# A change to a kernel

A Trainium2 kernel in Tile for eight cores. Each change is traced through the code before it is run; then its result is given, and at the end why.

## The inputs

From the reference program:

~~~python
kernel_name = 'mk_adj_preln_d2_adj_128_656e69'
~~~

The reference program's inputs, by name, type and shape, before any split over the cores:

~~~text
x: bfloat16 [16, 1024, 128]
adj: bfloat16 [16, 1024, 1024]
nodemask: bfloat16 [16, 1024]
L0_gnn_weight: bfloat16 [4, 128, 128]
L0_gnn_w_ih: bfloat16 [4, 384, 128]
L0_gnn_w_hh: bfloat16 [4, 384, 128]
L0_gnn_b_ih: bfloat16 [4, 384]
L0_gnn_b_hh: bfloat16 [4, 384]
L1_gnn_W: bfloat16 [4, 128, 128]
L1_gnn_b: bfloat16 [4, 128]
L1_gnn_gamma: bfloat16 [4, 128]
L1_gnn_beta: bfloat16 [4, 128]
~~~

## The kernel

This version passes the check below.

~~~python
from concourse import mybir
from concourse.libnrt import (
    PhysicalAddress,
    get_dma_mask_from_physical,
    logical_to_physical_core_id,
)
BF = mybir.dt.bfloat16
F32 = mybir.dt.float32
ACT = mybir.ActivationFunctionType
ALU = mybir.AluOpType
EPS = 1e-5
NTOT = 16384.0
def input_shard_spec():
    c = ("core_a", "core_b", "hbm")
    return {"x": (c, None, None), "adj": (c, None, None), "nodemask": (c, None)}
def kernel(tc, ins, outs):
    nc = tc.nc
    out = outs[0]
    x, adj, nodemask = ins["x"], ins["adj"], ins["nodemask"]
    v, s_, pe, gp, sp = nc.vector, nc.scalar, nc.tensor, nc.gpsimd, nc.sync
    with (
        tc.sbuf_pool(name="const", bufs=1) as cp,
        tc.sbuf_pool(name="work", bufs=2) as wp,
        tc.sbuf_pool(name="state", bufs=4) as hp,
        tc.tile_pool(name="dram", bufs=1, space=mybir_dram()) as dp,
        tc.psum_pool(name="psA", bufs=2) as psA,
        tc.psum_pool(name="psG", bufs=1) as psG,
        tc.psum_pool(name="psT", bufs=2) as psT,
    ):
        E = mybir.EngineType
        xs = [cp.tile([128, 8, 128], BF, name=f"x{b}") for b in range(2)]
        xr = [cp.tile([128, 8, 128], BF, name=f"xr{b}") for b in range(2)]
        A = [cp.tile([128, 8, 1024], BF, name=f"A{b}") for b in range(2)]
        AT = [cp.tile([128, 8, 1024], BF, name=f"AT{b}") for b in range(2)]
        wn = [cp.tile([128, 3, 128], BF, name=f"wn{j}") for j in range(2)]
        w0n = cp.tile([128, 128], BF, name="w0n")
        rows = cp.tile([36, 128], BF, name="rows")
        wT = {nm: cp.tile([128, 4, 384], BF, name=f"{nm}T") for nm in ("w_ih", "w_hh")}
        W0T = cp.tile([128, 4, 128], BF, name="W0T")
        W1 = cp.tile([128, 4, 128], BF, name="W1")
        bbc = cp.tile([128, 384], BF, name="bbc")
        maskb = cp.tile([128, 2, 1024], BF, name="maskb")
        def load_x(b):
            for h in range(2):
                sp.dma_start(
                    out=xs[b][:, h * 4 : h * 4 + 4, :],
                    in_=x[b, h * 512 : (h + 1) * 512, :].rearrange("(p k) c -> p k c", k=4),
                )
        def load_A(b, hf, k):
            sp.dma_start(
                out=A[b][:, k : k + 4, hf * 512 : (hf + 1) * 512],
                in_=adj[b, k * 128 : (k + 4) * 128, hf * 512 : (hf + 1) * 512].rearrange("(p k) n -> p k n", k=4),
            )
        def load_AT(i):
            sp.dma_start(out=AT[i // 8][:, i % 8, :],
                         in_=adj[i // 8, :, (i % 8) * 128 : (i % 8 + 1) * 128], transpose=True)
        with tc.manual_schedule(engines={E.SP}):
            load_x(0)
            load_A(0, 0, 0)
            sp.dma_start(out=wn[0][:], in_=ins["L0_gnn_w_ih"][0].rearrange("(p g) d -> p g d", g=3))
            sp.dma_start(out=w0n[:], in_=ins["L0_gnn_weight"][0])
            load_A(0, 1, 0)
            load_A(0, 0, 4)
            sp.dma_start(out=wn[1][:], in_=ins["L0_gnn_w_hh"][0].rearrange("(p g) d -> p g d", g=3))
            load_x(1)
            load_A(0, 1, 4)
            for hf in range(2):
                for k in (0, 4):
                    load_A(1, hf, k)
        ident = cp.tile([128, 128], BF, name="ident")
        identf = cp.tile([128, 128], F32, name="identf")
        ones = cp.tile([128, 128], F32, name="ones")
        negsq = cp.tile([128, 128], F32, name="negsq")
        gp.memset(ones[:], 1.0)
        gp.affine_select(out=identf[:], in_=ones[:], compare_op=ALU.is_equal, fill=0.0, base=0,
                         pattern=[[-1, 128]], channel_multiplier=1)
        gp.dma_start(out=rows[0:12, :], in_=ins["L0_gnn_b_ih"][:, :].rearrange("l (g p) -> (l g) p", p=128))
        gp.dma_start(out=rows[12:24, :], in_=ins["L0_gnn_b_hh"][:, :].rearrange("l (g p) -> (l g) p", p=128))
        gp.dma_start(out=rows[24:28, :], in_=ins["L1_gnn_gamma"][:, :])
        gp.dma_start(out=rows[28:32, :], in_=ins["L1_gnn_beta"][:, :])
        gp.dma_start(out=rows[32:36, :], in_=ins["L1_gnn_b"][:, :])
        mhalf = cp.tile([128, 4], F32, name="mhalf")
        gp.memset(mhalf[:], -0.5)
        epsT = cp.tile([128, 1], F32, name="epsT")
        v.memset(epsT[:], EPS)
        dummy = cp.tile([128, 1], F32, name="dummy")
        dummy2 = cp.tile([128, 1], F32, name="dummy2")
        al = [cp.tile([128, 8, 14 if i == 3 else 8], F32, name=f"al{i}") for i in range(4)]
        gp.memset(al[3][:], 0.0)
        hNt = [[cp.tile([128, 8, 132], BF, name=f"hN{b}{j}") for j in range(2)] for b in range(2)]
        for b in range(2):
            for j in range(2):
                gp.memset(hNt[b][j][:, :, 128:129], 1.0)
        def gq(q):
            return A[q // 2][:].rearrange("p k n -> p (k n)")[:, (q % 2) * 3584 : (q % 2 + 1) * 3584].rearrange(
                "p (r e) -> p r e", r=7
            )
        class LN:
            def __init__(self, src, dst4, use_sqrt, ndve, late=False, ks=range(4)):
                self.late = late
                self.ks, self.sl = ks, slice(ks[0], ks[-1] + 1)
                self.src, self.dst, self.use_sqrt, self.nact = src, dst4, use_sqrt, 4 - ndve
                self.mv = wp.tile([128, 4, 2], F32, name="lnmv")
                self.st = wp.tile([128, 4, 6], F32, name="lnst")
                self.rs = wp.tile([128, 4], F32, name="lnrs")
                self.nm = wp.tile([128, 4], F32, name="lnnm")
            def bn(self, ks):
                for k in ks:
                    v.bn_stats(out=self.st[:, k, :], in_=self.src(k))
            def stats(self):
                self.bn(self.ks)
                self.aggr()
            def aggr(self):
                for k in self.ks:
                    v.bn_aggr(out=self.mv[:, k, :], in_=self.st[:, k, :])
                if not self.late:
                    self.stats2()
            def stats2(self):
                sl = self.sl
                if self.use_sqrt:
                    self.sd = wp.tile([128, 4], F32, name="lnsd")
                    s_.activation(self.sd[:, sl], self.mv[:, sl, 1], ACT.Sqrt, bias=epsT[:])
                else:
                    v.tensor_scalar(self.rs[:, sl], self.mv[:, sl, 1], EPS, None, ALU.add)
                    gp.tensor_tensor(self.rs[:, sl], self.rs[:, sl], mhalf[:, sl], ALU.pow)
            def scale(self):
                sl = self.sl
                if self.use_sqrt:
                    v.reciprocal(self.rs[:, sl], self.sd[:, sl])
                v.scalar_tensor_tensor(out=self.nm[:, sl], in0=self.mv[:, sl, 0], scalar=-1.0, in1=self.rs[:, sl],
                                       op0=ALU.mult, op1=ALU.mult)
            def apply(self, ks=None):
                rs, nm, na = self.rs, self.nm, self.nact
                for k in ks or self.ks:
                    if k < na:
                        s_.activation(self.dst[:, k, :], self.src(k), ACT.Relu, bias=nm[:, k : k + 1], scale=rs[:, k : k + 1])
                        continue
                    v.tensor_scalar(self.dst[:, k, :], self.src(k), rs[:, k : k + 1], nm[:, k : k + 1], ALU.mult, ALU.add)
                    if k % 2 == 1:
                        v.tensor_scalar(self.dst[:, k - 1 : k + 1, :], self.dst[:, k - 1 : k + 1, :], 0.0, None, ALU.max)
        def a_mm(p, lhs, rhs, hf, ks):
            for k in ks:
                pe.matmul(p[:], lhs[:, k, 0:128], rhs[:, k, hf * 512 : (hf + 1) * 512], start=(k == 0), stop=(k == 7))
        hT = [None, None]
        hNd = [None, None]
        cols = cp.tile([128, 36], F32, name="cols")
        brz = cp.tile([128, 12], F32, name="brz")
        nb = cp.tile([128, 384], BF, name="nb")
        weff = cp.tile([128, 4, 384], BF, name="weff")
        hz = [cp.tile([128, 1024], BF, name=f"hz{b}") for b in range(2)]
        nz = [cp.tile([128, 1024], BF, name=f"nz{b}") for b in range(2)]
        hmT = [cp.tile([128, 1024], BF, name=f"hmT{b}") for b in range(2)]
        hN = [hNt[0][0], hNt[1][0]]
        xT = cp.tile([128, 512], BF, name="xT")
        hzx = cp.tile([128, 512], BF, name="hzx")
        degc = cp.tile([128, 16], F32, name="degc")
        degb = cp.tile([128, 2048], F32, name="degb")
        def make_weff(l):
            p = psT.tile([128, 512], F32, name="pt")
            pe.matmul(p[:, 0:384], W0T[:, l, :], wT["w_ih"][:, l, :], start=True, stop=True)
            s_.copy(weff[:, l, :], p[:, 0:384])
        def input_ln(b, ndve):
            hNd[b] = hp.tile([128, 8, 128], BF, name=f"hNd{b}", bufs=2)
            return [LN(lambda k, h=h: xs[b][:, h * 4 + k, :], hNd[b][:, h * 4 : h * 4 + 4, :], b == 0, ndve[h])
                    for h in range(2)]
        def input_T(b, h, evac):
            p = psT.tile([128, 512], F32, name="pt")
            for kk in range(4):
                pe.matmul(p[:, kk * 128 : (kk + 1) * 128], hNd[b][:, h * 4 + kk, :], ident[:], start=True, stop=True)
            evac(hT[b][:, h * 512 : (h + 1) * 512], p[:])
        def weights0(j):
            nm = ("w_ih", "w_hh")[j]
            p = psG.tile([128, 512], F32, name=("pr", "pz")[j])
            for g in range(3):
                pe.matmul(p[:, g * 128 : (g + 1) * 128], wn[j][:, g, :], ident[:], start=True, stop=True)
            if j == 0:
                pe.matmul(p[:, 384:512], w0n[:], ident[:], start=True, stop=True)
                s_.copy(W0T[:, 0, :], p[:, 384:512])
            s_.copy(wT[nm][:, 0, :].rearrange("d (p g) -> d g p", g=3),
                    p[:, 0:384].rearrange("d (g p) -> d g p", g=3))
        def biases():
            if True:
                pc = psT.tile([128, 512], F32, name="pt")
                pe.matmul(pc[:, 0:36], rows[:], ident[0:36, 0:36], start=True, stop=True)
                s_.copy(cols[:], pc[:, 0:36])
                v.tensor_add(brz[:], cols[:, 0:12], cols[:, 12:24])
        def load_w(dst, nm):
            sp.dma_start(out=dst[:, 1:4, :].rearrange("d l g -> d (l g)"),
                         in_=ins[nm][1:4].rearrange("l g d -> (l g) d"), transpose=True)
        class Gate:
            def __init__(self, b, l, hf, mT, hnew, hNnew):
                self.b, self.l, self.hf, self.mT, self.hnew, self.hNnew = b, l, hf, mT, hnew, hNnew
                self.sl = slice(hf * 512, (hf + 1) * 512)
                self.h = hT[b]
            def mm(self, wi_first=False):
                self.wi_first = wi_first
                self.mm_a()
                self.mm_b()
            def mm_a(self):
                wi, wh = weff[:, self.l, :], wT["w_hh"][:, self.l, :]
                mT = self.mT
                hv = self.h[:, self.sl]
                if self.l == 3:
                    hv = hv.rearrange("c (k p) -> c p k", k=4)
                self.pr = psG.tile([128, 512], F32, name="pr")
                self.pz = psG.tile([128, 512], F32, name="pz")
                if self.hf == 1 and self.b == 1 and self.l == 3:
                    self.px = psA.tile([128, 512], F32, name="pa")
                    self.ph = psA.tile([128, 512], F32, name="pa")
                elif self.hf == 0:
                    self.px = psG.tile([128, 512], F32, name="px")
                    self.ph = psG.tile([128, 512], F32, name="ph")
                else:
                    self.px = psT.tile([128, 512], F32, name="pt")
                    self.ph = psT.tile([128, 512], F32, name="pt")
                if self.wi_first:
                    pe.matmul(self.pr[:], wi[:, 0:128], mT[:], start=True, stop=False)
                    pe.matmul(self.px[:], wi[:, 256:384], mT[:], start=True, stop=True)
                    pe.matmul(self.pr[:], wh[:, 0:128], hv, start=False, stop=True)
                    pe.matmul(self.ph[:], wh[:, 256:384], hv, start=True, stop=True)
                    self.hv = hv
                    return
                pe.matmul(self.pr[:], wh[:, 0:128], hv, start=True, stop=False)
                pe.matmul(self.pr[:], wi[:, 0:128], mT[:], start=False, stop=True)
                pe.matmul(self.ph[:], wh[:, 256:384], hv, start=True, stop=True)
                pe.matmul(self.px[:], wi[:, 256:384], mT[:], start=True, stop=True)
                self.hv = hv
            def mm_b(self):
                wi, wh = weff[:, self.l, :], wT["w_hh"][:, self.l, :]
                pe.matmul(self.pz[:], wh[:, 128:256], self.hv, start=True, stop=False)
                pe.matmul(self.pz[:], wi[:, 128:256], self.mT[:], start=False, stop=True)
            def r(self):
                l = self.l
                self.rt = wp.tile([128, 512], BF, name="r")
                s_.activation(self.rt[:], self.pr[:], ACT.Sigmoid, bias=brz[:, l * 3 : l * 3 + 1])
            def t(self, split=False):
                l = self.l
                self.tt = wp.tile([128, 512], F32, name="t")
                v.scalar_tensor_tensor(out=self.tt[:], in0=self.ph[:], scalar=cols[:, 12 + l * 3 + 2 : 12 + l * 3 + 3],
                                       in1=self.rt[:], op0=ALU.add, op1=ALU.mult)
                if not split:
                    self.t2()
            def t2(self):
                v.tensor_add(self.tt[:], self.tt[:], self.px[:])
            def z(self):
                l = self.l
                self.zt = wp.tile([128, 512], BF, name="z")
                s_.activation(self.zt[:], self.pz[:], ACT.Sigmoid, bias=brz[:, l * 3 + 1 : l * 3 + 2])
            def n(self):
                l = self.l
                self.nt = wp.tile([128, 512], BF, name="n")
                s_.activation(self.nt[:], self.tt[:], ACT.Tanh, bias=cols[:, l * 3 + 2 : l * 3 + 3])
            def blend(self):
                b, sl, n, hf = self.b, self.sl, self.nt, self.hf
                d = wp.tile([128, 512], BF, name="d")
                v.tensor_sub(d[:], self.h[:, sl], n[:])
                v.tensor_mul(d[:], self.zt[:], d[:])
                v.tensor_add(self.hnew[:, sl], n[:], d[:])
                sp.dma_start(out=self.hNnew[:, hf * 4 : hf * 4 + 4, :], in_=self.hnew[:, sl], transpose=True)
            def pre_zm(self, e):
                self.zm = wp.tile([128, 512], BF, name="zm")
                e.tensor_tensor(self.zm[:], self.zt[:], maskb[:, self.b, self.sl], ALU.mult)
            def pre_hz(self, e):
                nat = lambda t: t.rearrange("c (p k) -> c p k", k=4)
                e.tensor_tensor(nat(hz[self.b][:, self.sl]), self.h[:, self.sl].rearrange("c (k p) -> c p k", k=4),
                                nat(self.zm[:]), ALU.mult)
            def pre_cm(self, e):
                self.c = wp.tile([128, 512], BF, name="cm")
                e.tensor_tensor(self.c[:], maskb[:, self.b, self.sl], self.zm[:], ALU.subtract)
            def pre(self):
                self.pre_zm(v)
                self.pre_hz(gp)
                self.pre_cm(v)
            def post(self):
                v.tensor_mul(nz[self.b][:, self.sl], self.nt[:], self.c[:])
        def bnd_x(b, hf):
            p = psT.tile([128, 512], F32, name="pt")
            pe.matmul(p[:], ident[:], xr[b][:, hf * 4 : hf * 4 + 4, :].rearrange("p k c -> p (k c)"), start=True, stop=False)
            return p
        def bnd_T(b, hf, p=None, parts=(range(4),), mid=None):
            lead = (b, hf) == (0, 0)
            if lead:
                p = psT.tile([128, 512], F32, name="pt")
            else:
                p = p or bnd_x(b, hf)
            for src in (hzx if lead else hz[b], nz[b]):
                if src is nz[b] and mid is not None:
                    mid()
                for kk in range(4):
                    k = hf * 4 + kk
                    pe.matmul(p[:, kk * 128 : (kk + 1) * 128], src[:, k * 128 : (k + 1) * 128], ident[:],
                              start=(lead and src is hzx and kk == 0), stop=(src is nz[b] and kk == 3))
            r = [LN(lambda k: p[:, k * 128 : (k + 1) * 128], hN[b][:, hf * 4 : hf * 4 + 4, 0:128], b == 1,
                    4 if b == 0 and hf == 1 else 0, b == 1, ks) for ks in parts]
            return r if len(r) > 1 else r[0]
        def rowsum(i, on_act):
            b, k = i // 8, i % 8
            if on_act:
                junk = wp.tile([128, 1024], BF, name="junka")
                s_.activation(junk[:], A[b][:, k, :], ACT.Copy, scale=-1.0, accum_out=degc[:, i : i + 1])
            else:
                junk = wp.tile([128, 1024], BF, name="junk")
                v.tensor_scalar(junk[:], A[b][:, k, :], -1.0, 0.0, ALU.mult, ALU.add, accum_out=degc[:, i : i + 1])
        def deg_finish():
            degd = dp.tile([2048], F32, name="degd")
            sp.dma_start(out=degd[:].rearrange("(g p k) -> p g k", g=4, k=4), in_=degc[:].rearrange("p (g k) -> p g k", k=4))
            sp.dma_start(out=degb[:], in_=degd[:].partition_broadcast(128))
        def evac_m(hf, p, l=0):
            m = wp.tile([128, 512], BF, name=f"mT{hf}")
            if l == 3:
                s_.copy(m[:], p[:])
            else:
                s_.copy(m[:].rearrange("c (k p) -> c k p", k=4), p[:].rearrange("c (p k) -> c k p", k=4))
            return m
        def step(b, l, nsum, nAT, hooks={}, pas=None, m0=None):
            hook = lambda nm: hooks[nm]() if nm in hooks else None
            if pas is not None:
                a_mm(pas[1], hNd[b], A[b], 1, range(8))
            else:
                pas = [psA.tile([128, 512], F32, name="pa") for _ in range(2)]
                a_mm(pas[0], hNd[b], A[b], 0, range(8))
                m0 = evac_m(0, pas[0], l)
                if nsum > 0:
                    rowsum(cnt[0], True)
                    cnt[0] += 1
                a_mm(pas[1], hNd[b], A[b], 1, range(4))
                if b == 0:
                    make_weff(l)
                hook("m")
                hook("a")
                a_mm(pas[1], hNd[b], A[b], 1, range(4, 7))
                hook("a2")
                a_mm(pas[1], hNd[b], A[b], 1, [7])
            hnew = hNnew = None
            if l < 3:
                hnew = hp.tile([128, 1024], BF, name=f"hT{b}", bufs=2)
                hNnew = hp.tile([128, 8, 128], BF, name=f"hNd{b}", bufs=2)
            g0 = Gate(b, l, 0, m0, hnew, hNnew)
            g0.mm()
            m1 = evac_m(1, pas[1], l)
            hook("g0")
            g1 = Gate(b, l, 1, m1, hnew, hNnew)
            g0.r()
            g0.z()
            hook("t0")
            g0.t()
            if l == 3:
                g1.mm()
                g0.pre()
                gp.tensor_tensor(hzx[:], hz[0][:, 0:512], xT[:], ALU.add)
                g1.r()
                g1.t()
                g0.n()
                g1.z()
                g0.post()
                g1.n()
                g1.pre()
                return g1
            g1.mm()
            g1.r()
            hook("t1")
            g1.t()
            g0.n()
            g1.z()
            hook("n0")
            g0.blend()
            g1.n()
            hook("n1")
            g1.blend()
            for j in range(nsum - 1 if l > 0 else nsum):
                rowsum(cnt[0], False)
                cnt[0] += 1
            for _ in range(nAT):
                load_AT(cnt[1])
                cnt[1] += 1
            if l < 3:
                hT[b] = hnew
                hNd[b] = hNnew
        def finish_uT(b, hf, p, st):
            u = wp.tile([128, 512], BF, name=f"u{b}{hf}")
            if st is None:
                s_.copy(u[:], p[:])
            else:
                s, tps = st
                tp = tps[b * 2 + hf]
                v.scalar_tensor_tensor(out=u[:], in0=p[:], scalar=s[:], in1=tp[:], op0=ALU.mult, op1=ALU.add)
            return u
        def emit_W(b, i, us, mid=None, evac=True, rest=None):
            evs = []
            dst = hNt[b][(i + 1) % 2]
            def half(hf):
                if b == 0 and i == 0:
                    p = psG.tile([128, 512], F32, name=("px", "pz")[hf])
                else:
                    p = psT.tile([128, 512], F32, name="pt")
                for kk in range(4):
                    pe.matmul(p[:, kk * 128 : (kk + 1) * 128], us[hf][:, kk * 128 : (kk + 1) * 128], W1[:, i, :],
                              start=True, stop=True)
                evs.append(lambda: v.tensor_tensor(
                    out=dst[:, hf * 4 : hf * 4 + 4, 0:128],
                    in0=p[:].rearrange("p (k c) -> p k c", k=4),
                    in1=nb[:, i * 128 : (i + 1) * 128].unsqueeze(1).to_broadcast([128, 4, 128]),
                    op=ALU.max,
                ))
                if evac:
                    evs[-1]()
            half(0)
            if rest is not None:
                rest.append(lambda: half(1))
            else:
                if mid is not None:
                    mid()
                half(1)
            hN[b] = dst
            return evs
        cnt = [0, 0]
        with tc.manual_schedule(engines={E.PE, E.Activation, E.DVE, E.SP, E.Pool}):
            wz = cp.tile([128, 512], BF, name="wz")
            v.memset(wz[:], 0.0)
            pw = psG.tile([128, 512], F32, name="ph")
            for _ in range(10):
                pe.matmul(pw[:], wz[:, 0:128], wz[:], start=True, stop=True)
            v.tensor_copy(ident[:], identf[:])
            pas = [psA.tile([128, 512], F32, name="pa") for _ in range(2)]
            lns = input_ln(0, (2, 4))
            hT[0] = hp.tile([128, 1024], BF, name="hT0", bufs=2)
            lns[0].stats()
            lns[1].bn([0, 1])
            lns[0].scale()
            lns[0].apply()
            a_mm(pas[0], hNd[0], A[0], 0, range(4))
            lns[1].bn([2, 3])
            lns[1].aggr()
            weights0(0)
            input_T(0, 0, s_.copy)
            s_.activation(dummy[:], W0T[:, 0, 0:1], ACT.Sigmoid, scale=0.0)
            lns[1].scale()
            lns[1].apply()
            a_mm(pas[1], hNd[0], A[0], 1, range(4))
            make_weff(0)
            a_mm(pas[0], hNd[0], A[0], 0, range(4, 8))
            m0 = evac_m(0, pas[0])
            weights0(1)
            lns = input_ln(1, (2, 2))
            lns[0].stats()
            input_T(0, 1, v.tensor_copy)
            biases()
            hnew = hp.tile([128, 1024], BF, name="hT0", bufs=2)
            hNnew = hp.tile([128, 8, 128], BF, name="hNd0", bufs=2)
            g0 = Gate(0, 0, 0, m0, hnew, hNnew)
            g0.mm(True)
            lns[1].bn([0, 1])
            g0.r()
            lns[0].scale()
            lns[0].apply()
            lns[1].bn([2, 3])
            lns[1].aggr()
            g0.z()
            g0.t(True)
            a_mm(pas[1], hNd[0], A[0], 1, range(4, 8))
            m1 = evac_m(1, pas[1])
            pas = [psA.tile([128, 512], F32, name="pa") for _ in range(2)]
            a_mm(pas[0], hNd[1], A[1], 0, range(4))
            lns[1].scale()
            lns[1].apply()
            g0.t2()
            g1 = Gate(0, 0, 1, m1, hnew, hNnew)
            g1.mm()
            g1.r()
            g0.n()
            a_mm(pas[0], hNd[1], A[1], 0, range(4, 8))
            m0 = evac_m(0, pas[0])
            g1.t()
            g1.z()
            hT[1] = hp.tile([128, 1024], BF, name="hT1", bufs=2)
            for h in range(2):
                sp.dma_start(out=hT[1][:, h * 512 : (h + 1) * 512].rearrange("c (k p) -> c k p", k=4),
                             in_=hNd[1][:, h * 4 : h * 4 + 4, :].rearrange("p k c -> p (k c)"), transpose=True)
            g1.n()
            load_w(W0T, "L0_gnn_weight")
            load_w(wT["w_ih"], "L0_gnn_w_ih")
            g0.blend()
            g1.blend()
            load_w(wT["w_hh"], "L0_gnn_w_hh")
            hT[0], hNd[0] = hnew, hNnew
            def load_xr(b):
                sp.dma_start(out=xr[b][:].rearrange("p (h k) c -> p h k c", h=2), in_=x[b].rearrange("(h k p) c -> p h k c", h=2, k=4))
            step(1, 0, 3, 3, pas=pas, m0=m0)
            for b in range(2):
                sp.dma_start(out=maskb[:, b, :], in_=nodemask[b, :].partition_broadcast(128))
            step(0, 1, 3, 3)
            sp.dma_start(out=xT[:], in_=x[0, 0:512, :], transpose=True)
            load_xr(0)
            step(1, 1, 3, 3)
            load_xr(1)
            step(0, 2, 3, 3)
            sp.dma_start(out=W1[:], in_=ins["L1_gnn_W"][:, :, :].rearrange("l c d -> c l d"))
            sp.dma_start(out=bbc[:], in_=ins["L1_gnn_b"][0:3, :].flatten().partition_broadcast(128))
            step(1, 2, 3, 4)
            v.tensor_scalar(negsq[:], identf[:], -NTOT * NTOT, None, ALU.mult)
            v.tensor_scalar(nb[:], bbc[:], -1.0, None, ALU.mult)
            g03 = step(0, 3, 1, 0)
            pas = [psA.tile([128, 512], F32, name="pa") for _ in range(2)]
            a_mm(pas[0], hNd[1], A[1], 0, range(8))
            m0 = evac_m(0, pas[0], 3)
            a_mm(pas[1], hNd[1], A[1], 1, range(4))
            deg_finish()
            bl0 = bnd_T(0, 0)
            g03.post()
            bl0.stats()
            a_mm(pas[1], hNd[1], A[1], 1, range(4, 8))
            bl1 = bnd_T(0, 1)
            m1 = evac_m(1, pas[1], 3)
            g0 = Gate(1, 3, 0, m0, None, None)
            g1 = Gate(1, 3, 1, m1, None, None)
            g0.mm()
            g0.r()
            bl1.stats()
            g0.z()
            bl0.scale()
            bl0.apply(range(1))
            g0.t(True)
            g0.pre_zm(v)
            g0.pre_hz(gp)
            bl1.scale()
            g0.t2()
            g1.mm()
            g1.r()
            bl0.apply(range(1, 4))
            g0.pre_cm(gp)
            g0.n()
            g1.z()
            g1.t(True)
            bl1.apply(range(2))
            g1.t2()
            g1.n()
            g0.post()
            g1.pre_zm(v)
            g1.pre_hz(gp)
            bl1.apply(range(2, 4))
            gp.tensor_copy(dummy2[:], al[3][:, 0, 0:1])
            us = {}
            p00 = psG.tile([128, 512], F32, name="ph")
            p01 = psG.tile([128, 512], F32, name="pr")
            p10 = psA.tile([128, 512], F32, name="pa")
            p11 = psA.tile([128, 512], F32, name="pa")
            s_.activation(dummy[:], g1.nt[:, 0:1], ACT.Sqrt, scale=0.0, bias=1.0)
            for k in range(6):
                if k == 3:
                    px0 = bnd_x(1, 0)
                if k == 5:
                    q0 = bnd_T(1, 0, px0)
                a_mm(p00, hN[0], AT[0], 0, [k])
                a_mm(p01, hN[0], AT[0], 1, [k])
            px1 = bnd_x(1, 1)
            a_mm(p00, hN[0], AT[0], 0, range(6, 8))
            us[0, 0] = finish_uT(0, 0, p00, None)
            a_mm(p01, hN[0], AT[0], 1, range(6, 8))
            q0.stats()
            q0.stats2()
            us[0, 1] = finish_uT(0, 1, p01, None)
            g1.pre_cm(v)
            q0.scale()
            g1.post()
            q0.apply()
            fin_w = []
            evs = emit_W(0, 0, [us[0, 0], us[0, 1]], evac=False, rest=fin_w)
            q1 = bnd_T(1, 1, px1, (range(2), range(2, 4)), fin_w[0])
            evs[0]()
            q1[0].stats()
            q1[0].stats2()
            q1[1].bn(range(2, 4))
            q1[1].aggr()
            q1[1].stats2()
            q1[0].scale()
            q1[1].scale()
            evs[1]()
            q1[0].apply()
            q1[1].apply()
            for k in range(4):
                a_mm(p10, hN[1], AT[1], 0, [k])
                a_mm(p11, hN[1], AT[1], 1, [k])
            a_mm(p10, hN[1], AT[1], 0, range(4, 8))
            us[1, 0] = finish_uT(1, 0, p10, None)
            a_mm(p11, hN[1], AT[1], 1, range(4, 8))
            us[1, 1] = finish_uT(1, 1, p11, None)
        with tc.collective(replica_groups=[list(range(8))], shared_outs=[t[:] for t in al] + [A[0][:], A[1][:]], sems=20) as cc:
            def hm_final(b, h):
                sl = slice(h * 512, (h + 1) * 512)
                v.scalar_tensor_tensor(out=hmT[b][:, sl], in0=hz[b][:, sl], scalar=cols[:, 31:32], in1=nz[b][:, sl],
                                       op0=ALU.add, op1=ALU.add)
            def exchange(i, st, mid=None):
                inc = cc.remote_dma_broadcast_einops(al[i][:], st[:], remote_sem=cc.sems[i], repeat="R p f -> S p R f")
                cc.wait_inc(cc.sems[i], inc, acquire=[al[i][:]])
                if mid is not None:
                    mid()
                mm = wp.tile([128, 2], F32, name="mm")
                v.tensor_reduce(mm[:], al[i][:].rearrange("p r (f q) -> p f r q", f=2), mybir.AxisListType.XY, ALU.add)
                var = wp.tile([128, 1], F32, name="var")
                v.scalar_tensor_tensor(out=var[:], in0=mm[:, 0:1], scalar=mm[:, 0:1], in1=mm[:, 1:2],
                                       op0=ALU.mult, op1=ALU.subtract)
                if i == 3:
                    nmean = wp.tile([128, 1], F32, name="nmean")
                    v.tensor_scalar(nmean[:], mm[:, 0:1], -1.0 / NTOT, None, ALU.mult)
                    v.tensor_scalar(var[:], var[:], 0.0, EPS * NTOT * NTOT, ALU.min, ALU.subtract)
                    v.reciprocal(var[:], var[:])
                    return var, nmean
                v.tensor_scalar(var[:], var[:], -1.0 / (NTOT * NTOT), 0.0, ALU.mult, ALU.max)
                sd = wp.tile([128, 1], F32, name="sd")
                s_.activation(sd[:], var[:], ACT.Sqrt, bias=epsT[:])
                mean = wp.tile([128, 1], F32, name="mean")
                v.tensor_scalar(mean[:], mm[:, 0:1], 1.0 / NTOT, None, ALU.mult)
                s = wp.tile([128, 1], F32, name="sS")
                v.reciprocal(s[:], sd[:])
                v.tensor_mul(s[:], s[:], cols[:, 24 + i : 25 + i])
                nt = wp.tile([128, 1], F32, name="nT")
                v.scalar_tensor_tensor(out=nt[:], in0=mean[:], scalar=s[:], in1=cols[:, 28 + i : 29 + i],
                                       op0=ALU.mult, op1=ALU.subtract)
                return s, nt
            def gram(b, pg, ks, first=True, last=True):
                for k in ks:
                    pe.matmul(pg[:, 0:129], hN[b][:, k, 0:128], hN[b][:, k, 0:129], start=(k == 0 and first),
                              stop=(k == 7 and last))
            def squares(b):
                h = hN[b]
                sq = wp.tile([128, 8, 128], BF, name="sq", bufs=1)
                for hf in range(2):
                    s_.activation(sq[:, hf * 4 : hf * 4 + 4, :], h[:, hf * 4 : hf * 4 + 4, 0:128], ACT.Square, scale=NTOT**0.5)
                h4 = wp.tile([128, 4, 128], BF, name="h4", bufs=1)
                gp.tensor_tensor(h4[:], h[:, 0:4, 0:128], h[:, 4:8, 0:128], ALU.add)
                h2 = wp.tile([128, 2, 128], BF, name="h2", bufs=1)
                gp.tensor_tensor(h2[:], h4[:, 0:2, :], h4[:, 2:4, :], ALU.add)
                return [(sq, 8), (h2, 2)]
            def moments(b, parts, pg, cs):
                one = hN[b][:, 0, 128:129]
                for (a, n), c in zip(parts, cs):
                    for k in range(n):
                        pe.matmul(pg[:, c : c + 1], a[:, k, :], one, start=(k == 0), stop=(k == n - 1))
            st3 = cp.tile([128, 14], F32, name="st3")
            gp.memset(st3[:, 6:7], 0.0)
            h3 = [cp.tile([128, 1024], BF, name=f"h3{b}") for b in range(2)]
            def emit_W3(j, b, c0, n, u):
                hs = h3[b][:, c0 : c0 + n]
                p = psT.tile([128, 512], F32, name="pt") if j % 2 == 0 else psA.tile([128, 512], F32, name="pa")
                pe.matmul(p[:, 0:n], W1[:, 3, :], u, start=True, stop=True)
                s_.activation(hs, p[:, 0:n], ACT.Relu, bias=cols[:, 35:36], accum_out=st3[:, j : j + 1])
                return j, hs, n
            def square3(a, on_act=False, c=slice(0, 512), col=None):
                j, hs, n = a
                hs = hs[:, c.start : min(n, c.stop)]
                n = min(n, c.stop) - c.start
                acc = st3[:, 7 + j : 8 + j] if col is None else st3[:, col : col + 1]
                if on_act:
                    sj = wp.tile([128, 512], BF, name="sja")
                    s_.activation(sj[:, 0:n], hs, ACT.Square, scale=NTOT**0.5, accum_out=acc)
                    return
                sj = wp.tile([128, 512], BF, name="sj")
                v.scalar_tensor_tensor(out=sj[:, 0:n], in0=hs, scalar=NTOT, in1=hs, op0=ALU.mult, op1=ALU.mult,
                                       accum_out=acc)
            parts = [(0, 0, 2), (0, 2, 4), (1, 0, 4), (2, 0, 4), (3, 0, 4)]
            def out_acc(j):
                q, k0, k1 = parts[j]
                if j == 1:
                    p = psA.tile([128, 512], F32, name="pa")
                else:
                    p = psG.tile([128, 512], F32, name=("px", None, "ph", "pr", "pz")[j])
                pe.matmul(p[:, 0 : (k1 - k0) * 128], ident[:],
                          xs[q // 2][:, (q % 2) * 4 + k0 : (q % 2) * 4 + k1, :].rearrange("p k c -> p (k c)"),
                          start=True, stop=False)
                for kk in range(k0, k1):
                    pe.matmul(p[:, (kk - k0) * 128 : (kk - k0 + 1) * 128],
                              hmT[q // 2][:, (q % 2) * 512 : (q % 2 + 1) * 512].rearrange("c (p k) -> c k p", k=4)[:, kk, :], ident[:],
                              start=False, stop=False)
                return p
            with tc.manual_schedule(engines={E.PE, E.DVE, E.Activation}):
                for i in range(1, 4):
                    sT = None
                    p00 = psA.tile([128, 512], F32, name="pa")
                    p01 = psA.tile([128, 512], F32, name="pa")
                    p10 = psG.tile([128, 512], F32, name="pr")
                    p11 = psG.tile([128, 512], F32, name="pz") if i < 3 else None
                    if i > 0:
                        pg = psG.tile([128, 512], F32, name="ph")
                        if i == 1:
                            gram(0, pg, range(8), last=False)
                        else:
                            sq0 = squares(0)
                        k0 = 2 if i == 1 else 3
                        emit_W(1, i - 1, [us[1, 0], us[1, 1]], lambda: a_mm(p00, hN[0], AT[0], 0, range(k0)))
                        if i < 3:
                            hm_final(i - 1, 0)
                        k1 = k0 + (3 if i == 1 else 1)
                        a_mm(p00, hN[0], AT[0], 0, range(k0, k1))
                        gram(1, pg, range(4), first=i > 1)
                        if i > 1:
                            pm = psG.tile([128, 512], F32, name="px")
                            moments(0, sq0, pm, (1, 0))
                        gram(1, pg, range(4, 8))
                        st = wp.tile([128, 8], F32, name="st")
                        v.memset(st[:], 0.0)
                        gj = wp.tile([128, 128], F32, name="gj")
                        if i > 1:
                            v.tensor_copy(st[:, 3:5], pm[:, 0:2])
                        v.tensor_copy(st[:, 2:3], pg[:, 128:129])
                        v.scalar_tensor_tensor(out=gj[:], in0=pg[:, 0:128], scalar=NTOT, in1=identf[:], op0=ALU.mult,
                                               op1=ALU.mult, accum_out=st[:, 5:6])
                        s, nt = exchange(i - 1, st, (lambda: hm_final(i - 1, 1)) if i < 3 else None)
                        tps = []
                        for q in range(4):
                            tp = wp.tile([128, 512], F32, name="Tp", bufs=4)
                            if i == 3 and q == 0:
                                v.tensor_scalar(tp[:], degb[:, 0:512], nt[:], None, ALU.mult)
                            else:
                                s_.activation(tp[:], degb[:, q * 512 : (q + 1) * 512], ACT.Copy, scale=nt[:])
                            tps.append(tp)
                        sT = (s, tps)
                        a_mm(p00, hN[0], AT[0], 0, range(k1, 8))
                    a_mm(p01, hN[0], AT[0], 1, range(8))
                    us[0, 0] = finish_uT(0, 0, p00, sT)
                    us[0, 1] = finish_uT(0, 1, p01, sT)
                    w = []
                    a_mm(p10, hN[1], AT[1], 0, range(6))
                    if i == 3:
                        w.append(emit_W3(0, 0, 0, 512, us[0, 0][:]))
                    a_mm(p10, hN[1], AT[1], 0, range(6, 8))
                    us[1, 0] = finish_uT(1, 0, p10, sT)
                    if i < 3:
                        a_mm(p11, hN[1], AT[1], 1, range(4))
                        emit_W(0, i, [us[0, 0], us[0, 1]])
                        a_mm(p11, hN[1], AT[1], 1, range(4, 8))
                        us[1, 1] = finish_uT(1, 1, p11, sT)
                        continue
                    u11 = wp.tile([128, 512], BF, name="u11")
                    w.append(emit_W3(1, 0, 512, 512, us[0, 1][:]))
                    square3(w[0])
                    square3(w[1], True)
                    pieces = ((0, 256), (256, 384), (384, 512))
                    for j, (c0, c1) in enumerate(pieces):
                        p = psG.tile([128, 512], F32, name=("px", "pz", "pr")[j])
                        for k in range(8):
                            pe.matmul(p[:, 0 : c1 - c0], hN[1][:, k, 0:128], AT[1][:, k, 512 + c0 : 512 + c1],
                                      start=(k == 0), stop=(k == 7))
                        v.scalar_tensor_tensor(out=u11[:, c0:c1], in0=p[:, 0 : c1 - c0], scalar=s[:],
                                               in1=tps[3][:, c0:c1], op0=ALU.mult, op1=ALU.add)
                        if j == 0:
                            w.append(emit_W3(2, 1, 0, 512, us[1, 0][:]))
                        if j == 2:
                            square3(w[2], c=slice(256, 512), col=13)
                        if j == 1:
                            square3(w[2], c=slice(0, 256))
                            w.append(emit_W3(3, 1, 512, 256, u11[:, 0:256]))
                    c0, c1 = pieces[1]
                    w.append(emit_W3(4, 1, 512 + c0, c1 - c0, u11[:, c0:c1]))
                    square3(w[4], True)
                    po = [out_acc(0)]
                    c0, c1 = pieces[2]
                    w.append(emit_W3(5, 1, 512 + c0, c1 - c0, u11[:, c0:c1]))
                    square3(w[3])
                    square3(w[5])
                    po += [out_acc(j) for j in range(1, 5)]
                ys, yqs = [], []
                with tc.manual_schedule(engines={E.PE, E.DVE, E.Activation}):
                    nrv, nmean = exchange(3, st3)
                    hcs = [wp.tile([128, 512], BF, name="hc", bufs=4) for _ in range(4)]
                    diag = wp.tile([128, 128], BF, name="diag")
                    s_.activation(diag[:], negsq[:], ACT.Sqrt, scale=nrv[:])
                    def center(q):
                        h = h3[q // 2][:, (q % 2) * 512 : (q % 2 + 1) * 512]
                        v.tensor_scalar(hcs[q][:], h, nmean[:], cols[:, 27:28], ALU.add, ALU.mult)
                    for q in range(4):
                        center(q)
                    for j, (q, k0, k1) in enumerate(parts):
                        n = (k1 - k0) * 128
                        for kk in range(k0, k1):
                            pe.matmul(po[j][:, (kk - k0) * 128 : (kk - k0 + 1) * 128],
                                      hcs[q][:].rearrange("c (p k) -> c k p", k=4)[:, kk, :], diag[:],
                                      start=False, stop=(kk == k1 - 1))
                        if j != 1:
                            yq = cp.tile([128, 512], BF, name=f"y{q}")
                        y = yq[:, k0 * 128 : k1 * 128]
                        if j in (0, 1, 3):
                            s_.copy(y, po[j][:, 0:n])
                        else:
                            v.tensor_copy(y, po[j][:, 0:n])
                        ys.append(y)
                        if j != 1:
                            yqs.append(yq)
            outr = out.rearrange("(r b) (h p k) c -> b h p r k c", b=2, h=2, k=4)
            chunks = [(0, 0, 128), (1, 0, 128)] + [(j, h * 64, h * 64 + 64) for j in range(2, 5) for h in range(2)]
            def rx(j):
                q, k0, k1 = parts[j]
                return gq(q)[:, :, k0 * 128 : k1 * 128]
            def store(e, j, p0, p1, r0, r1, src):
                q, k0, k1 = parts[j]
                e.dma_start(out=outr[q // 2, q % 2][p0:p1, r0:r1, k0:k1],
                            in_=src.rearrange("p r (k c) -> p r k c", c=128))
            for arm in tc.SwitchCoreId([E.Pool, E.SP, E.Activation]):
                me = arm.logical % 8
                if me == 0:
                    cc.wait_entry_barrier(synchronizes=[A[0][:], A[1][:]])
                    def own(q):
                        (sp, gp, sp, s_)[q].dma_start(out=outr[q // 2, q % 2][:, 0, :],
                                                        in_=yqs[q][:].rearrange("p (k c) -> p k c", k=4))
                    def near(i):
                        j, p0, p1 = chunks[i]
                        cc.wait_inc(cc.sems[4 + i], 48, acquire=[rx(j)[p0:p1, 0:3, :]])
                        store(sp, j, p0, p1, 1, 4, rx(j)[p0:p1, 0:3, :])
                    def far(i):
                        j, p0, p1 = chunks[i]
                        cc.wait_inc(cc.sems[12 + i], 32, acquire=[rx(j)[p0:p1, 3:7, :]])
                        store(s_, j, p0, p1, 4, 8, rx(j)[p0:p1, 3:7, :])
                    for q in range(4):
                        own(q)
                    for j in range(8):
                        near(j)
                        far(j)
                    continue
                tgt = logical_to_physical_core_id(arm.logical - me, arm.node_id_4, trn_type="TRN2")
                pa_ = PhysicalAddress.from_phys(tgt, node_id=arm.node_id_4)
                mask = get_dma_mask_from_physical(arm.pa.phys, tgt)
                for i, (j, p0, p1) in enumerate(chunks):
                    cc.remote_dma(rx(j)[p0:p1, me - 1, :], ys[j][p0:p1, :], remote_sem=cc.sems[(4 if me < 4 else 12) + i],
                                  pid=pa_.pnc, routing_id=pa_.rid, dma_engine_mask=mask)
def mybir_dram():
    import concourse.bass as bass
    return bass.MemoryType.DRAM
~~~

## The check

Each version is built for the chip and then run in the instruction-level simulator with its race detector on. The run must end, and the outputs must be finite and agree with the reference within bounds. A version can fail by a data race, a semaphore race, a deadlock, NaN or inf, wrong values, a read of memory that it has not written, or a refusal by the build. The simulator fills memory that was never written with NaN and refuses most reads of bytes that still belong to an earlier tile. Tile gives a tile its slot at its first write; tiles of one tag take their slots in the order in which the code first writes them, while other ready work may be reordered; a deadlock over slots is found when the kernel is built. The race detector takes semaphore waits and drains, with what follows from them, as order. Queue order serves between TensorE's matmuls and transposes, except in the row-tile case below; on another engine it does not order a compute instruction's write after an earlier compute instruction's read, whatever the distance. It also counts as data races, when nothing orders them, two engines on one PSUM bank and 32-partition quadrant, reads included; two matmuls from different row tiles of one tiling mode into one bank and quadrant; and two Pool instructions in which different Q7 cores both read or both write the same 16 partitions, the cores being counted from each operand's start partition. A wait on an engine's compute instruction covers its earlier compute instructions. Most reads of SBUF or PSUM bytes last written under another tensor's name are refused, padding included.

## Change 1, to the kernel above

~~~diff
--- before.py
+++ after.py
@@ -584,14 +584,14 @@
             us[1, 0] = finish_uT(1, 0, p10, None)
             a_mm(p11, hN[1], AT[1], 1, range(4, 8))
             us[1, 1] = finish_uT(1, 1, p11, None)
-        with tc.collective(replica_groups=[list(range(8))], shared_outs=[t[:] for t in al] + [A[0][:], A[1][:]], sems=20) as cc:
+        with tc.collective(replica_groups=[list(range(8))], shared_outs=[t[:] for t in al] + [A[0][:], A[1][:]], sems=17) as cc:
             def hm_final(b, h):
                 sl = slice(h * 512, (h + 1) * 512)
                 v.scalar_tensor_tensor(out=hmT[b][:, sl], in0=hz[b][:, sl], scalar=cols[:, 31:32], in1=nz[b][:, sl],
                                        op0=ALU.add, op1=ALU.add)
             def exchange(i, st, mid=None):
-                inc = cc.remote_dma_broadcast_einops(al[i][:], st[:], remote_sem=cc.sems[i], repeat="R p f -> S p R f")
-                cc.wait_inc(cc.sems[i], inc, acquire=[al[i][:]])
+                inc = cc.remote_dma_broadcast_einops(al[i][:], st[:], remote_sem=cc.sems[(12, 13, 14, 16)[i]], repeat="R p f -> S p R f")
+                cc.wait_inc(cc.sems[(12, 13, 14, 16)[i]], inc, acquire=[al[i][:]])
                 if mid is not None:
                     mid()
                 mm = wp.tile([128, 2], F32, name="mm")
@@ -803,11 +803,11 @@
                                                         in_=yqs[q][:].rearrange("p (k c) -> p k c", k=4))
                     def near(i):
                         j, p0, p1 = chunks[i]
-                        cc.wait_inc(cc.sems[4 + i], 48, acquire=[rx(j)[p0:p1, 0:3, :]])
+                        cc.wait_inc(cc.sems[i], 48, acquire=[rx(j)[p0:p1, 0:3, :]])
                         store(sp, j, p0, p1, 1, 4, rx(j)[p0:p1, 0:3, :])
                     def far(i):
                         j, p0, p1 = chunks[i]
-                        cc.wait_inc(cc.sems[12 + i], 32, acquire=[rx(j)[p0:p1, 3:7, :]])
+                        cc.wait_inc(cc.sems[8 + i], 32, acquire=[rx(j)[p0:p1, 3:7, :]])
                         store(s_, j, p0, p1, 4, 8, rx(j)[p0:p1, 3:7, :])
                     for q in range(4):
                         own(q)
@@ -819,7 +819,7 @@
                 pa_ = PhysicalAddress.from_phys(tgt, node_id=arm.node_id_4)
                 mask = get_dma_mask_from_physical(arm.pa.phys, tgt)
                 for i, (j, p0, p1) in enumerate(chunks):
-                    cc.remote_dma(rx(j)[p0:p1, me - 1, :], ys[j][p0:p1, :], remote_sem=cc.sems[(4 if me < 4 else 12) + i],
+                    cc.remote_dma(rx(j)[p0:p1, me - 1, :], ys[j][p0:p1, :], remote_sem=cc.sems[(0 if me < 4 else 8) + i],
                                   pid=pa_.pnc, routing_id=pa_.rid, dma_engine_mask=mask)
 def mybir_dram():
     import concourse.bass as bass
~~~

### Trace

1. Hunks in order.
- `sems=20` becomes `sems=17`: valid indices are 0..16.
- `exchange` moves from `cc.sems[i]` to `cc.sems[(12, 13, 14, 16)[i]]`, in both the broadcast and its wait.
- `near(i)` moves from `4 + i` to `i`. `far(i)` moves from `12 + i` to `8 + i`. The counts 48 and 32 stay.
- Sender bases change from 4/12 to 0/8.
- No buffer, PSUM bank, pool tag or shape is touched.

2. Index range. `chunks` has 2 + 3*2 = 8 entries, so i runs 0..7. Near uses 0..7, far 8..15, exchanges 12, 13, 14, 16. The highest is 16, within 17. No index is out of bounds.

3. Sender/receiver match. For i=0, a sender with me=1..3 raises 0, and `near(0)` waits on 0. A sender with me=4..7 raises 8, and `far(0)` waits on 8. For i=4 these are 4 and 12; for i=7 they are 7 and 15. Each wait has its increments: three near senders (48 = 3*16) and four far senders (32 = 4*8). These counts, `dma_engine_mask` and the acquired slices `0:3` and `3:7` are unchanged. No wait is starved by the renumbering.

4. Sharing. Before the change every index had one role. Now 12 serves exchange 0 and far(4), 13 serves exchange 1 and far(5), and 14 serves exchange 2 and far(6). Semaphore 15 serves only far(7), and 16 only exchange 3. Near 0..7 is unshared. On cores other than 0, no far increment reaches 12..14, because the far target is `arm.logical - me`.

5. Can a far increment from core 4 reach core 0's semaphore 12 before core 0 has passed its exchange 0 wait? Backwards from the sender: `cc.remote_dma(..., ys[j][p0:p1, :])` reads `y`, copied from `po[j]`, whose last matmuls read `diag` and `hcs`. `diag` has `scale=nrv[:]`, and `center` uses `nmean`; both are returned by `exchange(3, st3)`. That call waits on semaphore 16 for its full `inc`, contributions of all eight cores, core 0 included. So core 0's st3 DMA comes earlier.

6. Core 0's st3: column 0 comes from `emit_W3(0, 0, 0, 512, us[0, 0][:])`, and `us[0, 0]` is `finish_uT(0, 0, p00, sT)` with sT from `exchange(2, ...)`. The broadcast reads the whole of st3, so it follows core 0's wait on 14. The exchange 2 `st` holds `gram` sums over `hN`, made by `emit_W` from `us` scaled with exchange 1's `s`; that puts it after the wait on 13. Exchange 1's `st` likewise follows the wait on 12. Hence all three waits on core 0 precede any far increment, through data and semaphore edges rather than queue luck.

7. Is the same true of all far senders and of every chunk? me=5, 6, 7 each run their own exchange 3 and need core 0's contribution. All `ys[j]`, j=0..4, have the same source. Far(4) is chunk (3, 0, 64), far(5) is (3, 64, 128), far(6) is (4, 0, 64): `ys[3]` and `ys[4]`, both after exchange 3. Closed by `nrv, nmean = exchange(3, st3)`.

8. Would exchange 3 have been safe on a shared index? Core 4 can finish exchange 3 while core 0 still waits for another core's increment or has not executed its wait. A far increment could then fill the count. The change gives it 16, which no chunk uses, so this danger does not arise.

9. The opposite direction: can late exchange increments satisfy far(4)'s wait? The exchange 0 wait takes the full `inc`, so all its increments have landed before core 0 proceeds. The Trainium skill's DMA page warns that two DMAs in flight sharing a semaphore let early completions fill an earlier wait. Here the earlier group is complete before the later one starts, so they are never in flight together.

10. Second use of a semaphore by `wait_inc`. If it waited for an absolute 32, far(4) would pass at once on exchange 0's leftover. The name and the increment-valued argument suggest a wait for a further rise, cumulative per semaphore. The body of `wait_inc` is not printed, and no semaphore was waited on twice before. The printed lines show no fault, but this remains a residual risk.

11. Weighing: indices fit, pairs match, and the only sharing is separated by a global exchange that needs core 0's progress. The riskiest new access is core 4..7 raising core 0's semaphore 14, shared with exchange 2; `exchange(3, st3)` on the private index 16 closes it. The forecast is a pass.

Verdict before the run: it passes the check (chance of passing: 77 in 100).

### Result

The version passed the check.

## Why change 1 passed

A near version failed with a semaphore race:

~~~text
concourse.bass_interp.WorkerRaceCondition: Worker process crashed during simulation: 1 (exit code 1)
Worker 1 raised bass_rust.SemaphoreRace: core 7 (I-1674) increments semaphore 116:collective_15_88 from 16 to 24 and is ordered neither after DVE's earlier waits for it nor after every update those waits counted: on hardware it may be what one of them saw instead.
~~~

From that version to this one:

~~~diff
--- before.py
+++ after.py
@@ -585,5 +585,5 @@
             a_mm(p11, hN[1], AT[1], 1, range(4, 8))
             us[1, 1] = finish_uT(1, 1, p11, None)
-        with tc.collective(replica_groups=[list(range(8))], shared_outs=[t[:] for t in al] + [A[0][:], A[1][:]], sems=16) as cc:
+        with tc.collective(replica_groups=[list(range(8))], shared_outs=[t[:] for t in al] + [A[0][:], A[1][:]], sems=17) as cc:
             def hm_final(b, h):
                 sl = slice(h * 512, (h + 1) * 512)
@@ -591,6 +591,6 @@
                                        op0=ALU.add, op1=ALU.add)
             def exchange(i, st, mid=None):
-                inc = cc.remote_dma_broadcast_einops(al[i][:], st[:], remote_sem=cc.sems[12 + i], repeat="R p f -> S p R f")
-                cc.wait_inc(cc.sems[12 + i], inc, acquire=[al[i][:]])
+                inc = cc.remote_dma_broadcast_einops(al[i][:], st[:], remote_sem=cc.sems[(12, 13, 14, 16)[i]], repeat="R p f -> S p R f")
+                cc.wait_inc(cc.sems[(12, 13, 14, 16)[i]], inc, acquire=[al[i][:]])
                 if mid is not None:
                     mid()
~~~

The place where this could most easily break is one semaphore slot of core 0 that first counts an exchange and later counts far sends from cores 4 to 7. Such a send must be ordered after core 0's wait for that exchange, or after every update that the wait counts. The message states the rule, and the Trainium skill's DMA page gives the same hazard for two DMAs in flight on one semaphore.

Slots 12, 13 and 14 are safe. A sender reads `ys[j]`, which needs `nrv, nmean = exchange(3, st3)` and so core 0's `st3`. That tile depends on `finish_uT` with the scale from `exchange(2, ...)`, which in turn depends on exchanges 1 and 0. Core 0's vector reads of `al[0]` to `al[2]` therefore come before any far send.

Exchange 3 has no such later step. A sender that finishes it knows that core 0 has sent, not that core 0 has waited, nor that all eight senders' updates have landed at core 0. The wait itself is held by core 0's vector read of `al[3]`, since `cc.wait_inc` merely announces the count. The near version used `cc.sems[12 + i]`, so exchange 3 and `far(7)` shared slot 15. Its message shows core 7 raising `collective_15` from 16 to 24, after the 16 of the exchange, ordered neither after DVE's wait nor after every update that the wait counted. The step of 8 is a far send to core 0 (32 over four senders), since a sender adds only 2 in an exchange. `(12, 13, 14, 16)[i]` with `sems=17` removes that sharing.

On a chip. No chip run of this version is shown, and a pass in the simulator leaves that open.

The trace in hindsight. Steps 5 to 7 decided it: the far sends need exchange 3, which needs core 0's `st3` and so its first three waits. Step 8 found the danger on which the near version failed. One side remark is false: in step 10 an absolute wait for 32 would not pass at once on the leftover of exchange 0, which is 16, but early, after two of the four far sends. Steps 5 and 9 also speak of `wait_inc` as holding the core; it holds the later reads and writes of the acquired buffer, which carry the same order here. Step 10 rested on the unprinted body of `wait_inc`; the pass settles for the simulator that a second announcement on a slot is counted on top of the first. The recount agrees: 8 chunks, slots 0 to 16, 3*16 = 48, 4*8 = 32, and 16 + 8 = 24 in the near message.

To carry over. When semaphore slots are merged across phases of a multi-core kernel, check that each later remote increment depends on something the receiver did after its earlier wait, or on every update which that wait counted; having received the receiver's own send for that same exchange is not enough.
